# A change to a kernel

A Trainium2 kernel in raw Bass. Each change is traced through the code before it is run; then its result is given, and at the end why.

## The inputs

From the reference program:

~~~python
kernel_name = 'mk_macaron_d1_jaxref_r4_83dea8'
~~~

The reference program's inputs, by name, type and shape:

~~~text
L0_attn_x: float32 [4, 512, 512]
L0_attn_qkv_w: float32 [16, 48]
L0_attn_conv_w0: float32 [8, 1, 3, 3]
L0_attn_conv_b0: float32 [8]
L0_attn_conv_w1: float32 [8, 1, 3, 3]
L0_attn_conv_b1: float32 [8]
L0_attn_proj_w: float32 [16, 16]
L0_attn_proj_b: float32 [16]
L0_attn_ln_w: float32 [16]
L0_attn_ln_b: float32 [16]
L0_ffn_w12: float32 [8, 512, 512]
L0_ffn_w3: float32 [8, 512, 256]
L0_ffn_router_w: float32 [8, 512]
L0_ffn_expert_bias: float32 [8]
L0_ffn_sw1: float32 [2048, 512]
L0_ffn_sw2: float32 [2048, 512]
L0_ffn_sw3: float32 [512, 2048]
~~~

## The kernel

This version passes the check below. Parts that the changes do not touch are left out, as marked.

~~~python
from contextlib import ExitStack
import concourse.bass as bass
from concourse import mybir
ALU = mybir.AluOpType
ACT = mybir.ActivationFunctionType
AX = mybir.AxisListType
F32 = mybir.dt.float32
BF16 = mybir.dt.bfloat16
I32 = mybir.dt.int32
P = 128
EPS = 1e-5
class Count:
    def __init__(self, sem):
        self.sem = sem
# ... lines 15 to 28 left out
def macaron(nc, x, wall, rwT, ebias, qkvw, projw, projb, convw, convb, lnw, lnb, out):
    ROWS, D = x.shape
    NDC = D // P
    E = rwT.shape[1]
    NU = (wall.shape[0] - 1) // 2
    WW = wall.shape[2]
    HC = 256
    KT = HC // P
    NT = ROWS // P
    IMG = 512
    TI = IMG // P
    IMAGES = ROWS // IMG
    NB = (2 * ROWS + E * (P - 1)) // P
    C = qkvw.shape[0]
    H = C // 2
    WL = 8
# ... lines 45 to 49 left out
    GU = 2 * NDC * HC
    W3OFF = GU
    PASSES = ((0, 0), (0, 1), (1, 0))
    UNIT = NU * KT
    UNITS = 2 * IMAGES
    SLOTS_ALL = UNITS * UNIT
    ROUTED_AT = (UNIT + 7, 7 * UNIT + 4)
    assert W3OFF + KT * D == WW and NB == 39 and UNIT == 16 and NU == E and NT == 16
    x1p = nc.dram_tensor("x1p", [ROWS, D], F32).ap()
    x1d = nc.dram_tensor("x1d", [ROWS, D], F32).ap()
    xln2 = nc.dram_tensor("xln2", [ROWS, D], F32).ap()
# ... lines 61 to 67 stand in the diff
    ctx = ExitStack()
    with ctx:
        def sb(name, shape, dt=F32):
            return ctx.enter_context(nc.sbuf_tensor(name, shape, dt))
        banks = [ctx.enter_context(nc.psum_tensor(f"bank{i}", [P, 512], F32)) for i in range(8)]
        psG, psU, psD, psS = banks[0], banks[1], banks[2:6], banks[6:8]
# ... lines 74 to 78 left out
        rows = sb("rows", [P, 9, D])
# ... lines 80 to 83 left out
        ident = sb("ident", [P, P])
# ... lines 85 to 114 left out
        def S(name):
            if name not in sems:
                sems[name] = Count(ctx.enter_context(nc.semaphore(name)))
            return sems[name]
# ... lines 119 to 128 left out
        def words(at, n, dt=F32):
            a = region[:, at:at + n]
            return a if dt == F32 else a.bitcast(dt)
        def T(q):
            return rows[:, q, :]
# ... lines 134 to 167 left out
        def split_part(kind, n):
            cols = slice(0, GU) if kind == "gu" else slice(GU, WW)
# ... lines 170 to 174 left out
        def raw_wait(e, kind, n):
            if n >= NU:
                e.wait_ge(S(f"expert_loaded{n - NU}").sem, 16)
# ... lines 178 to 181 left out
        def act_split(e, kind, n):
            dst, cols = split_part(kind, n)
            raw_wait(e, kind, n)
            if kind == "gu" and 2 <= n < NU:
                e.wait_ge(S("h_u").sem, 2 * n - 2)
# ... lines 187 to 193 left out
            e.activation(dst[:, 0, cols], raw_of(n)[:, cols], ACT.Copy).then_inc(S("w_high").sem, 1)
        def vec_split(e, kind, n):
            dst, cols = split_part(kind, n)
            e.wait_ge(S("w_high").sem, SPLIT_NO[kind, n] + 1)
            e.tensor_tensor(dst[:, 1, cols], raw_of(n)[:, cols], dst[:, 0, cols], ALU.subtract).then_inc(S("w_low").sem, 1)
        def split_done(kind, n):
            return SPLIT_NO[kind, n] + 1
        def load_raw(e, n):
            q = n % 2
            src = wall[2 * n if n < NU else 2 * (n - NU) + 1].rearrange("p w -> p w")
            if 2 <= n < NU or n >= NU + E - 2:
                e.wait_ge(S("w_low").sem, split_done("down", n - 2 if n < NU else n - E))
            if n >= NU:
                e.dma_start(raw_of(n), src).then_inc(S(f"expert_loaded{n - NU}").sem, 16)
                return
            e.dma_start(raw[q][:, 0:GU], src[:, 0:GU]).then_inc(S(f"raw_gu_loaded{q}").sem, 16)
            e.dma_start(raw[q][:, GU:WW], src[:, GU:WW]).then_inc(S(f"raw_down_loaded{q}").sem, 16)
# ... lines 211 to 222 left out
        def load_gu(e, s):
            u, m = s // UNIT, s % UNIT // KT + 2
            w = order_of(u)[m]
            if u == 1:
                e.wait_ge(S(f"split_stored{w % 2}").sem, 16 * NU // 2)
            e.wait_ge(S("h_u").sem, s + 1)
            e.dma_start(wb[:, w % 2, :, 0:GU], wsplit[w, :, :, 0:GU]).then_inc(S(f"gu_loaded{w % 2}").sem, 16)
        def load_down(e, s):
            u, m = s // UNIT, s % UNIT // KT + 2
            w = order_of(u)[m]
            e.wait_ge(S("h_d").sem, 4 * (s + 1))
# ... lines 234 to 314 stand in the diff
                    m = e.matmul(ps[:, 0:E], self.xT32[:, c * P:(c + 1) * P], rw[:, c, :],
                                 start=(c == 0), stop=(c == NDC - 1))
                m.then_inc(S("side_made").sem, 1)
            def act_logits(self, e, ps):
                e.activation(scores[:, self.n % NT, :], ps[:, 0:E], ACT.Copy).then_inc(S("side_read").sem, 1)
# ... lines 320 to 329 left out
        EVACS = [(UNIT, 0, x, x1p, False), (ROUTED_AT[0], 1, x, x1p, False), (2 * UNIT, 1, x1p, x1d, True),
                 (3 * UNIT, 2, x1p, x1d, True), (4 * UNIT, 3, x1p, x1d, True), (5 * UNIT, 0, x2d, x2p, False),
                 (6 * UNIT, 1, x2d, x2p, False), (7 * UNIT, 2, x2d, x2p, False), (ROUTED_AT[1], 3, x2d, x2p, False),
                 (8 * UNIT, 3, None, out, False)]
# ... lines 334 to 340 stand in the diff
                self.v = v
                self.end, self.i, self.src, self.dst, self.ln = EVACS[v]
                self.k = sum(ev[4] for ev in EVACS[:v])
            def tile(self, tt):
                return T((5, 8, 2, 6)[tt] if self.v == LAST else tt)
            def rows(self, tt):
                return slice(self.i * IMG + tt * P, self.i * IMG + (tt + 1) * P)
# ... lines 348 to 358 stand in the diff
                v = self.v
                for tt in range(TI):
                    t = self.tile(tt)
                    if v == LAST:
                        e.wait_ge(S("c_sum").sem, 2 * NT - TI + tt + 1)
                    else:
                        e.wait_ge(S(f"ev_x{tt}").sem, 16 * (v + 1))
                    e.wait_ge(S("h_d").sem, 4 * (self.end - 1) + tt + 1)
                    e.scalar_tensor_tensor(out=t, in0=psD[tt][:], scalar=0.5, in1=t, op0=ALU.mult,
                                           op1=ALU.add).then_inc(S("ev").sem, 1)
                if self.ln:
                    for tt in range(TI):
                        e.wait_ge(S("ev").sem, 4 * v + tt + 1)
# ... lines 372 to 375 left out
            def vec_norm(self, e):
                for tt in range(TI):
                    e.wait_ge(S("ev_rstd").sem, 4 * self.k + tt + 1)
                    e.wait_ge(S(f"ev_stored{tt}").sem, EV_STORED[self.v] - 16)
                    e.tensor_scalar(T(tt), T(tt), mv[:, 4 + tt, 0:1], rstd[:, 4 + tt, :], ALU.subtract,
                                    ALU.mult).then_inc(S("ev_ln").sem, 1)
            def sp_store(self, e):
                for tt in range(TI):
                    e.wait_ge(S("ev").sem, 4 * self.v + tt + 1)
                    e.dma_start(self.dst[self.rows(tt), :], self.tile(tt)).then_inc(S(f"ev_stored{tt}").sem, 16)
            def sp_store_ln(self, e):
                for tt in range(TI):
                    e.wait_ge(S("ev_ln").sem, 4 * self.k + tt + 1)
                    e.dma_start(xln2[self.rows(tt), :], T(tt)).then_inc(S(f"ev_stored{tt}").sem, 16)
        def evacuated(e, v):
            for tt in range(TI):
                e.wait_ge(S(f"ev_stored{tt}").sem, EV_STORED[v])
# ... lines 393 to 401 left out
        class Combine:
# ... lines 403 to 425 left out
            def pool_gather(self, e):
                if self.m % NT == 0:
                    for k in range(NB - 2, NB):
                        e.wait_ge(S(f"y_stored{k % 2}").sem, y_stored(self.f, k))
# ... lines 430 to 434 left out
            def sp_load(self, e):
                self.free(e)
                e.dma_start(self.r, self.src[self.rows, :]).then_inc(S(f"c_x{self.q}").sem, 16)
            def sp_store(self, e):
# ... lines 439 to 441 left out
                e.dma_start(self.dst[self.rows, :], self.r).then_inc(S(f"c_out{self.q}").sem, 16)
                if self.ln:
                    e.wait_ge(S("c_ln").sem, self.m + 1)
                    e.dma_start(xln2[self.rows, :], self.a).then_inc(S(f"c_out{self.q}").sem, 16)
# ... lines 446 to 464 left out
        def gathered(f, k):
            return 16 * (f * (NB // RX) + k // RX + 1)
        def y_stored(f, k):
# ... lines 468 to 472 left out
        def pe_ranks(e, f, ps):
# ... lines 474 to 476 left out
            e.matmul(ps[:, P:P + NT * E], ones[:], msum, start=True, stop=True,
                     skip_group_check=True).then_inc(S("side_made").sem, 1)
        def act_ranks(e, f, ps):
            e.activation(ranked, ps[:, 0:2 * P], ACT.Copy).then_inc(S("side_read").sem, 1)
        def vec_list(e, o, f, k):
# ... lines 482 to 484 left out
            e.wait_ge(S("side_made").sem, piece("list", f, 0) if k else piece("ranks", f))
# ... lines 486 to 497 left out
        def pe_list(e, f, k, ps):
# ... lines 499 to 501 left out
            m.then_inc(S("side_made").sem, 1)
        def vec_idx(e, o, f):
            e.wait_ge(S("side_read").sem, piece("list", f, 1))
# ... lines 505 to 509 left out
        def route(e, o, f):
# ... lines 511 to 528 left out
            def then(ins):
# ... lines 530 to 539 stand in the diff
            for k in range(2):
# ... lines 541 to 574 left out
            e.wait_ge(S("side_read").sem, piece("ranks", f))
# ... lines 576 to 615 left out
        def bias_product(e, ps):
            e.wait_ge(c_in.sem, CONSTS)
            e.matmul(ps[0:1, 0:P], cbcol, projf, start=True, stop=True).then_inc(S("side_made").sem, 1)
# ... lines 619 to 622 left out
        def attention_constants(e, o):
# ... lines 624 to 635 left out
            e.wait_ge(S("side_read").sem, piece("bias", 0))
# ... lines 637 to 659 left out
            yield
# ... lines 661 to 667 stand in the diff
        NORM_SLOT = [b + 2 for b in B_SLOT[:-1]] + [B_SLOT[-1] + 2]
        OUT_AT = [((n + 1, 4), (n + 1, 5)) for n in NORM_SLOT]
# ... lines 670 to 686 stand in the diff
        LIST_SLOT = [s + 4 for s in ROUTE_SLOT]
        assert all(LIST_SLOT[f] + 3 < ROUTED_AT[f] for f in range(2))
        PIECES = [t[ROWS] + ("rows", n, 0) for n, t in enumerate(TILE)]
        PIECES += [t[LOGITS] + ("logits", n, 0) for n, t in enumerate(TILE)]
# ... lines 691 to 701 left out
        PIECE_NO = {p[2:]: k for k, p in enumerate(PIECES)}
        def pieces_at(s, pos):
            return [(k, p[2:]) for k, p in enumerate(PIECES) if p[:2] == (s, pos)]
        def piece(kind, n, m=0):
# ... lines 706 to 713 stand in the diff
        SHARE = {"scores": 2.5, "values": 2.6, "max": 1.5, "sums": 1.3, "merge": 2.8}
# ... lines 715 to 721 stand in the diff
        COMBINE_SLOT = [ROUTED_AT[0] + 2 * (m // 3) + m % 3 // 2 for m in range(8)]
        COMBINE_SLOT += [2 * UNIT + 3 + 2 * (m // 3) + m % 3 // 2 for m in range(8)]
        COMBINE_SLOT += [ROUTED_AT[1] + 2 * (m // 3) + m % 3 // 2 for m in range(NT)]
        WORK_SLOT = []
        for h, (d, b) in enumerate(zip(D_SLOT, B_SLOT)):
            left = [spare(h, s) for s in range(d, b)]
# ... lines 728 to 741 left out
        class Half:
# ... lines 743 to 761 left out
            def sp_load(self, e):
# ... lines 763 to 765 left out
                else:
                    e.wait_ge(S("side_made").sem, piece("out", h - 2, 1))
# ... lines 768 to 774 left out
            def sp_reload(self, e):
                e.wait_ge(S("side_made").sem, piece("qkv", min(self.h + 1, HALVES - 1), WL - 1))
# ... lines 777 to 779 left out
            def sp_store(self, e):
                e.wait_ge(S("side_read").sem, piece("out", self.h, 1))
# ... lines 782 to 784 left out
            def pe_turn(self, e, m, ps):
# ... lines 786 to 790 left out
                mm.then_inc(S("side_made").sem, 1)
            def act_turn(self, e, m, ps):
# ... lines 793 to 797 left out
                e.activation(self.tok[:, m * 512:(m + 1) * 512], ps[:], ACT.Copy).then_inc(S("side_read").sem, 1)
            def pe_qkv(self, e, g, ps):
                e.wait_ge(S("side_read").sem, piece("turn", self.h, g // 4))
                e.matmul(ps[:, 0:3 * P], self.tok[:, g * P:(g + 1) * P], wqkv[:],
                         start=True, stop=True).then_inc(S("side_made").sem, 1)
            def act_qkv(self, e, g, ps):
# ... lines 804 to 811 left out
                e.activation(third[:, :, :, g], ps[:, 5 * n:6 * n].rearrange("p (j c) -> p j c", j=WL),
                             ACT.Copy).then_inc(S("side_read").sem, 1)
# ... lines 814 to 819 left out
            def vec_work(self, e, o, kind, r, k):
                h = self.h
                two = slice(k * 2 * P // 2, (k + 1) * 2 * P // 2)
                if kind == "scores":
                    if r == 0 and k == 0:
                        e.wait_ge(S("side_read").sem, piece("qkv", h, WL - 1))
# ... lines 826 to 865 left out
            def pool_conv(self, e, o, r):
                e.wait_ge(S("t_s").sem, 2 * self.h + r + 1)
                v = self.V[r].rearrange("p (w c b) -> p w b c", w=WL, c=H)
                to = self.K[r].rearrange("p (w b c) -> p w b c", w=WL, b=WL)
# ... lines 870 to 884 left out
            def pe_back(self, e, m, ps):
# ... lines 886 to 890 left out
                mm.then_inc(S("side_made").sem, 1)
            def act_back(self, e, m, ps):
                e.activation(self.back[:, m * 512:(m + 1) * 512], ps[:], ACT.Copy).then_inc(S("side_read").sem, 1)
            def pe_proj(self, e, k, ps):
                if self.h == 0 and k == 0:
                    e.wait_ge(S("bias_moved").sem, 48)
                e.wait_ge(S("side_read").sem, piece("back", self.h, k // 2))
# ... lines 898 to 902 left out
                mm.then_inc(S("side_made").sem, 1)
            def act_proj(self, e, k, ps):
                two = ps[:].rearrange("p (t s c) -> p t s c", s=2, c=C)
                cols = slice(k * 2 * P, (k + 1) * 2 * P)
                e.activation(self.sq[:, cols].rearrange("p (t c) -> p t c", c=C), two[:, :, 0, :], ACT.Square)
                e.activation(self.dl[:, cols].rearrange("p (t c) -> p t c", c=C), two[:, :, 1, :],
                             ACT.Copy).then_inc(S("side_read").sem, 1)
# ... lines 910 to 913 left out
            def vec_spread(self, e, o):
                e.wait_ge(S("side_read").sem, piece("proj", self.h, 3))
# ... lines 916 to 932 left out
            def pe_out(self, e, m, ps):
# ... lines 934 to 938 left out
                mm.then_inc(S("side_made").sem, 1)
            def act_out(self, e, m, ps):
                dst = self.back.rearrange("p (g j) -> p j g", j=WL)[:, 4 * m:4 * m + 4, :]
                e.activation(dst, ps[:].rearrange("p (j g) -> p j g", j=4), ACT.Copy).then_inc(S("side_read").sem, 1)
        def preps(s, stage):
            return [Prep(n) for n in range(2 * NT) if TILE[n][stage] == s]
# ... lines 945 to 948 left out
        def evac_ln_at(s):
            return [Evac(v) for v, at in enumerate(EV_AT) if at + 1 == s and EVACS[v][4]]
        at = [R_QKV]
        def take(n, dt=F32):
            a = words(at[0], n, dt)
            at[0] += n
# ... lines 955 to 976 stand in the diff
                    for v in range(LAST):
                        if s == EV_LOAD[v]:
# ... lines 979 to 985 left out
                    for c in combines(s + 1):
                        if c.m % NT >= WAYS:
# ... lines 988 to 995 stand in the diff
                    if s == 2 * UNIT + 1:
                        e.wait_ge(S("x3_kept").sem, 16)
                        e.wait_ge(S("h_u").sem, 2 * UNIT)
                        e.dma_start(xT[1][:], xT3d).then_inc(S("x_moved").sem, 16)
                    if 0 <= s < UNIT and s % 2 == 0:
# ... lines 1001 to 1003 left out
                    for h in range(HALVES):
# ... lines 1005 to 1007 left out
                            Half(h).sp_reload(e)
# ... lines 1009 to 1018 stand in the diff
                    if s in ROUTED_AT:
# ... lines 1020 to 1022 left out
                evacuated(e, LAST)
                combined(e, KEPT)
            @blk.tensor
            def _(e):
# ... lines 1027 to 1041 left out
                def down(s, tt):
                    w, k = chunk(s), s % 2
                    first, last = s == 0 or s in EV_AT, s + 1 in EV_AT
                    if first and s:
                        e.wait_ge(S("ev").sem, 4 * EV_AT.index(s) + tt + 1)
                    if s in ROUTED_AT and tt >= 2:
                        e.wait_ge(S("r_yo").sem, NB * (ROUTED_AT.index(s) + 1))
# ... lines 1049 to 1061 left out
                def sides(s, pos):
                    for k, (kind, n, m) in pieces_at(s, pos):
                        ps = psS[k % 2]
                        if k >= 2:
                            e.wait_ge(S("side_read").sem, k - 1)
# ... lines 1067 to 1086 left out
                def slot(s):
                    u = s // UNIT
                    if s < 0:
                        for pos in range(6):
# ... lines 1091 to 1097 stand in the diff
                        if s < UNIT:
                            e.wait_ge(S("w_low").sem, split_done("gu", chunk(s)))
                        elif s % UNIT >= 2 * KT:
                            q, v = chunk_loaded(u, s % UNIT // KT)
# ... lines 1102 to 1122 left out
                def flush(s):
                    down_ready(s)
# ... lines 1125 to 1143 stand in the diff
                        for c in range(NDC):
# ... lines 1145 to 1151 stand in the diff
                        m.then_inc(S("r_h").sem, 1)
                    def hidden_T(k):
# ... lines 1154 to 1162 left out
                    def down_of(k):
                        e.wait_ge(S("r_hT").sem, NB * f + k + 1)
                        if k >= 2:
                            e.wait_ge(S("r_yo").sem, NB * f + k - 1)
# ... lines 1167 to 1174 left out
                    e.wait_ge(S("p_slot").sem, f + 1)
                    e.wait_ge(S("w_low").sem, len(SPLITS))
# ... lines 1177 to 1186 stand in the diff
                    hidden_T(NB - 1)
                    down_of(NB - 1)
# ... lines 1189 to 1195 left out
            def _(e):
                def load(dst, src):
                    e.dma_start(dst, src).then_inc(c_in.sem, 16)
                def const_load(k):
# ... lines 1200 to 1211 left out
                        load(projf[part, part], projw)
                    elif k == 9:
# ... lines 1214 to 1219 stand in the diff
                        e.wait_ge(S("side_made").sem, k + 1)
                        if kind == "rows":
                            Prep(n).act_rows(e, ps)
                        elif kind == "logits":
                            Prep(n).act_logits(e, ps)
                        elif kind == "ranks":
                            act_ranks(e, n, ps)
                        elif kind == "list":
                            e.activation(lists[:, m, :], ps[:, 0:2 * NB], ACT.Copy).then_inc(S("side_read").sem, 1)
                        elif kind == "bias":
                            e.activation(bprod[0:1, :], ps[0:1, 0:P], ACT.Copy).then_inc(S("side_read").sem, 1)
# ... lines 1231 to 1240 left out
                def slot(s):
# ... lines 1242 to 1252 left out
                    if s >= 0:
                        e.wait_ge(S("h_mul").sem, s + 1)
                        if s >= 2:
                            e.wait_ge(S("h_d").sem, 4 * (s - 1))
# ... lines 1257 to 1262 stand in the diff
                    if s == BIAS_SLOT + len(BIAS_STEPS):
# ... lines 1264 to 1272 left out
                    for f in range(2):
                        if s == SIGMOID_SLOT[f]:
# ... lines 1275 to 1285 stand in the diff
                            e.wait_ge(S("r_mul").sem, NB * f + k - 1)
                        e.activation(sg[k % 2], psH[k % 2][:, 0:HC], ACT.Silu).then_inc(S("r_silu").sem, 1)
# ... lines 1288 to 1290 left out
                        e.activation(hb[k % 2][:, 0, :], hf[k % 2], ACT.Copy).then_inc(S("r_hbh").sem, 1)
                    def result(k):
                        e.wait_ge(S("r_y").sem, NB * f + k + 1)
# ... lines 1294 to 1303 stand in the diff
                    result(NB - 1)
# ... lines 1305 to 1309 left out
            def _(e):
# ... lines 1311 to 1318 left out
                def other_constants():
# ... lines 1320 to 1329 left out
                    o.do(e.affine_select(out=tri[:], in_=ones[:], pattern=[[1, P]], compare_op=ALU.is_gt,
                                         fill=0.0, base=0, channel_multiplier=-1))
                    o.sync()
                    e.engine_nop().then_inc(c_zero.sem, 1)
                def gather_rows(f, k):
                    if k == 0:
# ... lines 1336 to 1342 stand in the diff
                def slot(s):
                    if s >= 0 and s not in ROUTED_AT:
                        e.wait_ge(S("h_hi").sem, s + 1)
                        e.tensor_tensor(hs[:, s % 2, 1, :], sgh[:, s % 2, :], hs[:, s % 2, 0, :],
                                        ALU.subtract).then_inc(S("h_lo").sem, 1)
# ... lines 1348 to 1379 left out
            def _(e):
                o = Own(e, own["dve"])
# ... lines 1382 to 1389 stand in the diff
                        e.tensor_tensor(sgh[:, s % 2, :], psU[:], sgh[:, s % 2, :], ALU.mult).then_inc(S("h_mul").sem, 1)
                    if s in ROUTED_AT:
                        e.wait_ge(S("h_hi").sem, s + 1)
                        e.tensor_tensor(hs[:, s % 2, 1, :], sgh[:, s % 2, :], hs[:, s % 2, 0, :],
                                        ALU.subtract).then_inc(S("h_lo").sem, 1)
                    for ev in evac_after(s):
                        ev.vec_sum(e, o)
# ... lines 1397 to 1404 stand in the diff
                        p.vec_stats(e, o)
                    for p in preps(s, NORMED):
                        if TILE[p.n][STATS] == s:
                            p.vec_norm(e)
                    for c in combines(s):
                        c.vec_sum(e, o)
# ... lines 1411 to 1416 stand in the diff
                        k = s - ROUTE_SLOT[f]
# ... lines 1418 to 1437 left out
                    for h in range(HALVES):
                        if s == NORM_SLOT[h]:
# ... lines 1440 to 1449 stand in the diff
                            e.wait_ge(S("r_hbl").sem, NB * f + k - 1)
                        e.tensor_tensor(hf[k % 2], psH[k % 2][:, HC:2 * HC], sg[k % 2], ALU.mult).then_inc(
                            S("r_mul").sem, 1)
                        e.wait_ge(S("r_hbh").sem, NB * f + k + 1)
                        e.tensor_tensor(hb[k % 2][:, 1, :], hf[k % 2], hb[k % 2][:, 0, :],
                                        ALU.subtract).then_inc(S("r_hbl").sem, 1)
                    def hidden_T(k):
                        e.wait_ge(S("r_HT").sem, NB * f + k + 1)
# ... lines 1458 to 1467 stand in the diff
                    hidden_T(NB - 1)
# ... lines 1469 to 1473 left out
def kernel(L0_attn_x, L0_attn_qkv_w, L0_attn_conv_w0, L0_attn_conv_b0, L0_attn_conv_w1, L0_attn_conv_b1, L0_attn_proj_w,
# ... lines 1475 to 1480 left out
    B, R, D = L0_attn_x.shape
    E = L0_ffn_w12.shape[0]
    NU = L0_ffn_sw1.shape[0] // 256
# ... lines 1484 to 1512 left out
~~~

## The check

Each version is built for the chip and then run in the instruction-level simulator with its race detector on. The run must end, and the outputs must be finite and agree with the reference within bounds. A version can fail by a data race, a semaphore race, a deadlock, NaN or inf, wrong values, a read of memory that it has not written, or a refusal by the build. The simulator fills memory that was never written with NaN and refuses most reads of bytes that still belong to an earlier tile. The race detector takes semaphore waits and drains, with what follows from them, as order. Queue order serves between TensorE's matmuls and transposes, except in the row-tile case below; on another engine it does not order a compute instruction's write after an earlier compute instruction's read, whatever the distance. It also counts as data races, when nothing orders them, two engines on one PSUM bank and 32-partition quadrant, reads included; two matmuls from different row tiles of one tiling mode into one bank and quadrant; and two Pool instructions in which different Q7 cores both read or both write the same 16 partitions, the cores being counted from each operand's start partition. A wait on an engine's compute instruction covers its earlier compute instructions. Most reads of SBUF or PSUM bytes last written under another tensor's name are refused, padding included.

## Change 1, to the kernel above

~~~diff
--- before.py
+++ after.py
@@ -61,7 +61,7 @@
     attd = nc.dram_tensor("attd", [ROWS, D], F32).ap()
     x2d = nc.dram_tensor("x2d", [ROWS, D], F32).ap()
     x2p = nc.dram_tensor("x2p", [ROWS, D], F32).ap()
-    xnd = nc.dram_tensor("xnd", [ROWS, D], F32).ap()
+    xnd = nc.dram_tensor("xnd", [ROWS, 2 * D], BF16).ap()
     sorted_y = nc.dram_tensor("sorted_y", [NB * P, D], F32).ap()
     xT3d = nc.dram_tensor("xT3d", [P, 2, NDC, IMG], BF16).ap()
     wsplit = nc.dram_tensor("wsplit", [NU, P, 2, WW], BF16).ap()
@@ -234,81 +234,95 @@
             e.dma_start(wb[:, w % 2, :, GU:WW], wsplit[w, :, :, GU:WW]).then_inc(S(f"down_loaded{w % 2}").sem, 16)
         def reload_after(s):
             return s >= UNIT and s % 2 == 1 and s % UNIT < UNIT - 2 * KT
-        def kept(n):
-            return 16 * (n // 2 + 1)
         def tile_slot(n):
             return TILE_SLOT[n]
         def row_of(n):
             t = n % NT
             return slice(t * P, (t + 1) * P)
+        def crossed(e, n):
+            e.wait_ge(S(f"p_xt{n % 4}").sem, 16 * (n // 4 + 1))
+        def kept(e, n):
+            e.wait_ge(S(f"p_kept{n % 4}").sem, 16 * (n // 4 + 1))
         class Prep:
             def __init__(self, n):
                 self.n, self.f, self.i, self.tt = n, n // NT, n % NT // TI, n % TI
                 self.j = n - NT
                 self.q = n % 2
-                self.xr = T(4 + self.q) if self.f else T(n % 4)
-                self.xc = T(6 + self.q)
+                self.low_rows = self.f and self.tt >= 2
+                base = 0 if self.low_rows else 4
+                self.xr = T(base + self.q) if self.f else T((0, 1, 2, 3, 6, 7)[n % 6])
+                self.xc = T(base + 2 + self.q) if self.f else self.xr
+                self.parts = T(base + self.q).bitcast(BF16)
                 self.xT32 = T(8)
                 self.to = XT[IMAGES * self.f + self.i]
                 self.cols = slice(self.tt * P, (self.tt + 1) * P)
+            def parts_free(self, e):
+                last = self.n - (4 if self.j >= 4 else 2)
+                if self.low_rows and self.j < 4:
+                    evacuated(e, 3)
+                elif last >= 0:
+                    kept(e, last)
+                    crossed(e, last)
             def sp_load(self, e):
                 n = self.n
                 if not self.f:
-                    if n >= 4:
-                        e.wait_ge(S("p_xc").sem, n - 3)
-                    e.dma_start(self.xr, x[row_of(n), :]).then_inc(S(f"x_loaded{n % 4}").sem, 16)
+                    if n >= 6:
+                        e.wait_ge(S("p_lo").sem, n - 5)
+                        e.wait_ge(S("side_made").sem, piece("rows", n - 6))
+                    e.dma_start(self.xr, x[row_of(n), :]).then_inc(S(f"x_loaded{n % 6}").sem, 16)
                     return
                 if self.tt == 0:
                     e.wait_ge(S("t_stored").sem, HALF_MOVES * (2 * self.i + 2))
-                if self.j >= 2:
-                    e.wait_ge(S(f"p_x2st{self.q}").sem, 16 * (self.j // 2))
-                e.wait_ge(S("p_xc").sem, n - 1)
-                e.dma_start(self.xr, x1d[row_of(n), :]).then_inc(S(f"p_rows{self.q}").sem, 16)
-                e.wait_ge(S("side_made").sem, piece("rows", n - 2))
-                e.wait_ge(S(f"p_kept{self.q}").sem, kept(n - 2))
-                e.dma_start(self.xc, attd[row_of(n), :]).then_inc(S(f"p_rows{self.q}").sem, 16)
+                if self.low_rows:
+                    evacuated(e, 3 + self.i)
+                self.parts_free(e)
+                e.dma_start(self.xr, x1d[row_of(n), :]).then_inc(S(f"p_rows{self.tt}").sem, 16)
+                if self.j >= 4:
+                    e.wait_ge(S("side_made").sem, piece("rows", n - 4))
+                    e.wait_ge(S("p_lo").sem, n - 3)
+                e.dma_start(self.xc, attd[row_of(n), :]).then_inc(S(f"p_rows{self.tt}").sem, 16)
             def sp_store(self, e):
                 if self.f:
                     e.wait_ge(S("p_x2").sem, self.j + 1)
-                    e.dma_start(x2d[row_of(self.n), :], self.xr).then_inc(S(f"p_x2st{self.q}").sem, 16)
-                e.wait_ge(S("p_xc").sem, self.n + 1)
-                e.dma_start(xnd[row_of(self.n), :], self.xc).then_inc(S(f"p_kept{self.q}").sem, 16)
+                    e.dma_start(x2d[row_of(self.n), :], self.xr).then_inc(S(f"p_x2st{self.tt}").sem, 16)
+            def sp_cross(self, e):
+                e.wait_ge(S("p_lo").sem, self.n + 1)
+                if self.f and self.tt == 0 and self.i < IMAGES - 1:
+                    e.wait_ge(S("h_u").sem, UNIT * (self.i + 2 + 1))
+                e.dma_start(self.to.rearrange("p a c r -> p (a c) r")[:, :, self.cols], self.parts,
+                            transpose=True).then_inc(S(f"p_xt{self.tt}").sem, 16)
+                e.dma_start(xnd[row_of(self.n), :], self.parts).then_inc(S(f"p_kept{self.tt}").sem, 16)
             def vec_stats(self, e, o):
                 n, q = self.n, self.q
                 if self.f:
-                    e.wait_ge(S(f"p_rows{q}").sem, 32 * (self.j // 2 + 1))
+                    e.wait_ge(S(f"p_rows{self.tt}").sem, 32 * (self.j // 4 + 1))
                     e.tensor_tensor(self.xr, self.xr, self.xc, ALU.add).then_inc(S("p_x2").sem, 1)
                     e.wait_ge(S("p_x2").sem, self.j + 1)
                 else:
-                    e.wait_ge(S(f"x_loaded{n % 4}").sem, 16 * (n // 4 + 1))
+                    e.wait_ge(S(f"x_loaded{n % 6}").sem, 16 * (n // 6 + 1))
                 row_stats(e, o, self.xr, q, "p_var")
             def pool_rstd(self, e):
                 pool_root(e, self.q, "p_var", "p_rstd", self.n)
             def vec_norm(self, e):
-                n = self.n
-                if not self.f and n >= 2:
-                    e.wait_ge(S("side_made").sem, piece("rows", n - 2))
-                    e.wait_ge(S(f"p_kept{self.q}").sem, kept(n - 2))
-                e.wait_ge(S("p_rstd").sem, n + 1)
+                e.wait_ge(S("p_rstd").sem, self.n + 1)
                 e.tensor_scalar(self.xc, self.xr, mv[:, self.q, 0:1], rstd[:, self.q, :], ALU.subtract,
                                 ALU.mult).then_inc(S("p_xc").sem, 1)
+            def act_high(self, e):
+                e.wait_ge(S("p_xc").sem, self.n + 1)
+                self.parts_free(e)
+                if self.f:
+                    e.wait_ge(S(f"p_x2st{self.tt}").sem, 16 * (self.j // 4 + 1))
+                e.activation(self.parts[:, 0:D], self.xc, ACT.Copy).then_inc(S("p_hi").sem, 1)
+            def vec_low(self, e):
+                e.wait_ge(S("p_hi").sem, self.n + 1)
+                e.tensor_tensor(self.parts[:, D:2 * D], self.xc, self.parts[:, 0:D], ALU.subtract).then_inc(S("p_lo").sem, 1)
             def pe_rows(self, e, ps):
                 e.wait_ge(S("p_xc").sem, self.n + 1)
                 for c in range(NDC):
                     m = e.transpose(ps[:, c * P:(c + 1) * P], self.xc[:, c * P:(c + 1) * P], ident[:])
                 m.then_inc(S("side_made").sem, 1)
             def act_rows(self, e, ps):
-                if self.n:
-                    e.wait_ge(S("p_lo").sem, self.n)
-                if self.f and self.tt == 0 and self.i < IMAGES - 1:
-                    e.wait_ge(S("h_u").sem, UNIT * (self.i + 2 + 1))
-                e.activation(self.xT32, ps[:], ACT.Copy)
-                e.activation(self.to[:, 0, :, self.cols], ps[:].rearrange("p (c r) -> p c r", c=NDC),
-                             ACT.Copy).then_inc(S("side_read").sem, 1)
-            def vec_low(self, e):
-                e.wait_ge(S("side_read").sem, piece("rows", self.n))
-                e.tensor_tensor(self.to[:, 1, :, self.cols], self.xT32.rearrange("p (c r) -> p c r", c=NDC),
-                                self.to[:, 0, :, self.cols], ALU.subtract).then_inc(S("p_lo").sem, 1)
+                e.activation(self.xT32, ps[:], ACT.Copy).then_inc(S("side_read").sem, 1)
             def pe_logits(self, e, ps):
                 e.wait_ge(S("side_read").sem, piece("rows", self.n))
                 for c in range(NDC):
@@ -334,7 +348,7 @@
         EV_AT = [ev[0] for ev in EVACS]
         EV_STORED = [16 * (v + 1 + sum(ev[4] for ev in EVACS[:v + 1])) for v in range(len(EVACS))]
         EV_LOAD = [at - 5 for at in EV_AT]
-        EV_LOAD[1], EV_LOAD[2], EV_LOAD[8] = EV_AT[1] - 4, EV_AT[2] - 2, EV_AT[8] - 3
+        EV_LOAD[0], EV_LOAD[1], EV_LOAD[2], EV_LOAD[8] = UNIT - 2, EV_AT[1] - 4, EV_AT[2] - 2, EV_AT[8] - 3
         LAST = len(EVACS) - 1
         class Evac:
             def __init__(self, v):
@@ -348,11 +362,17 @@
             def sp_load(self, e):
                 v = self.v
                 if v == 0:
-                    e.wait_ge(S("p_xc").sem, NT)
+                    e.wait_ge(S("p_lo").sem, NT)
+                    e.wait_ge(S("side_made").sem, piece("rows", NT - 1))
                 elif v in (2, 3):
                     combined(e, NT // 2 * (v - 1))
                 else:
                     evacuated(e, v - 1)
+                if 4 <= v < 8:
+                    for n in range(NT + 4 * (v - 4) + 2, NT + 4 * (v - 3)):
+                        kept(e, n)
+                        crossed(e, n)
+                        e.wait_ge(S("side_made").sem, piece("rows", n))
                 for tt in range(TI):
                     e.dma_start(T(tt), self.src[self.rows(tt), :]).then_inc(S(f"ev_x{tt}").sem, 16)
             def vec_sum(self, e, o):
@@ -530,10 +550,11 @@
                 o.do(ins)
                 o.sync()
             e.wait_ge(S("p_sc").sem, f + 1)
-            for q in range(2):
-                e.wait_ge(S(f"p_kept{q}").sem, kept(16 * f + 14 + q))
+            for n in range(NT * f + 12, NT * f + NT):
+                kept(e, n)
+                crossed(e, n)
                 if f:
-                    e.wait_ge(S(f"p_x2st{q}").sem, 16 * 8)
+                    e.wait_ge(S(f"p_x2st{n % 4}").sem, 16 * IMAGES)
             yield
             then(e.tensor_tensor(sel, scores[:], over_e(eb[:]), ALU.add))
             yield
@@ -661,7 +682,7 @@
         HALF_MOVES = 16 * 8
         BIAS_SLOT, BIAS_STEPS = UNIT - 4, (5, 5, 4, 4)
         CONST_SLOT = 1
-        LOADED, STATS, NORMED, ROWS, LOGITS = range(5)
+        LOADED, STATS, NORMED, HIGH, ROWS, LOGITS = range(6)
         D_SLOT = [ROUTED_AT[0] + 6 + 35 * h // 4 for h in range(HALVES)]
         LOAD_SLOT = [ROUTED_AT[0] + 1, ROUTED_AT[0] + 5] + [d - 4 for d in D_SLOT[2:]]
         B_SLOT = D_SLOT[1:] + [D_SLOT[-1] + 8]
@@ -670,17 +691,17 @@
         TILE = []
         for n in range(NT):
             at = n - 7 if n < 4 else n - 4
-            loaded = None if n < 4 else TILE[n - 4][NORMED] + 1
-            TILE.append((loaded, at, at + 1, (at + 2, 0), (at + 2, 3 if n < 4 else 4)))
+            rows_at, logits_at = ((n // 2, 3 * (n % 2)), (n // 2, 3 * (n % 2) + 2)) if n < 4 else ((at + 2, 0), (at + 2, 4))
+            TILE.append((n - 5 if n >= 6 else None, at, at + 1, at + 2, rows_at, logits_at))
         for i in range(IMAGES):
             ready = OUT_AT[2 * i + 1][1][0] + 1
             if i < IMAGES - 1:
-                for k, at in enumerate((ready + 1, ready + 2, ready + 4, ready + 5)):
-                    TILE.append((at - 1 if k else ready, at, at + 1, (at + 2, 0), (at + 2, 4)))
+                for at in (ready + 1, ready + 2, ready + 3, ready + 4):
+                    TILE.append((at - 1, at, at + 1, at + 2, (at + 2, 0), (at + 2, 4)))
             else:
                 for at in (ready + 1, ready + 2):
-                    TILE.append((at, at, at, (at + 1, 1), (at + 1, 2)))
-                    TILE.append((at, at, at, (at + 1, 3), (at + 1, 5)))
+                    TILE.append((at - 1, at, at, at + 1, (at + 1, 1), (at + 1, 2)))
+                    TILE.append((at - 1, at, at, at + 1, (at + 1, 3), (at + 1, 5)))
         START = TILE[0][STATS]
         SIGMOID_SLOT = [TILE[NT * f + NT - 1][LOGITS][0] for f in range(2)]
         ROUTE_SLOT = [s + 1 for s in SIGMOID_SLOT]
@@ -706,8 +727,6 @@
             return PIECE_NO[kind, n, m] + 1
         def pieces_before(s):
             return sum(p[0] < s for p in PIECES)
-        def lows_at(s, early):
-            return [n for n, t in enumerate(TILE) if t[ROWS][0] == s and (t[ROWS][1] == 0) == early]
         WORKS = [("scores", 0, x) for x in range(4)] + [("max", 0, 0)] + [("scores", 1, x) for x in range(4)] + [
             ("max", 1, 0), ("sums", 0, 0)] + [("values", 0, x) for x in range(4)] + [("sums", 1, 0)] + [
             ("values", 1, x) for x in range(4)] + [("merge", 0, 0)]
@@ -715,7 +734,7 @@
         PE_SHARE = {"rows": 0.7, "logits": 0.6, "turn": 0.7, "qkv": 0.65, "back": 0.7, "proj": 1.2, "out": 0.7}
         def spare(h, s):
             left = 7.5 - 0.8 + sum(PE_SHARE.get(p[2], 1.0) for p in PIECES if p[0] == s)
-            left -= sum(2.2 * (t[STATS] == s) + 0.6 * (t[NORMED] == s) + 0.7 * (t[ROWS][0] == s) for t in TILE)
+            left -= sum(2.2 * (t[STATS] == s) + 0.6 * (t[NORMED] == s) + 0.7 * (t[HIGH] == s) for t in TILE)
             left -= 7.0 * (s in NORM_SLOT) + 2.8 * (s in EV_AT)
             left -= sum((1.5 + 2.0 * (m < TI)) * (at == s) for m, at in enumerate(COMBINE_SLOT))
             return max(left, 0.5)
@@ -955,22 +974,19 @@
             assert at[0] <= R_SMALL
             return a
         RX = 3
-        xs = [take(D) for _ in range(RX)]
-        xsT = [take(D, BF16).rearrange("p (a n) -> p a n", a=2) for _ in range(2)]
+        xs = [take(D, BF16) for _ in range(RX)]
+        xsT = [take(D, BF16) for _ in range(RX)]
         sg = [take(HC) for _ in range(2)]
         hf = [take(HC) for _ in range(2)]
         hb = [take(HC, BF16).rearrange("p (a n) -> p a n", a=2) for _ in range(2)]
         hT = [take(HC, BF16).rearrange("p (a k n) -> p a k n", a=2, k=KT) for _ in range(2)]
         yo = [take(D) for _ in range(2)]
-        psH, psX, psHT, psY = banks[0:2], banks[6], banks[7][:].bitcast(BF16)[:, 0:2 * HC], banks[4:6]
+        psH, psHT, psY = banks[0:2], banks[7][:].bitcast(BF16)[:, 0:2 * HC], banks[4:6]
         with nc.Block() as blk:
             @blk.sync
             def _(e):
-                for n in range(4):
+                for n in range(6):
                     Prep(n).sp_load(e)
-                load_raw(e, 0)
-                load_raw(e, 1)
-                load_raw(e, NU)
                 def slot(s):
                     for p in preps(s, LOADED):
                         p.sp_load(e)
@@ -988,8 +1004,13 @@
                             c.sp_load(e)
                     for p in preps(s, NORMED):
                         p.sp_store(e)
+                    for p in preps(s, HIGH):
+                        p.sp_cross(e)
+                    if s == -1:
+                        load_raw(e, NU)
                     if s == UNIT:
-                        e.wait_ge(S("p_lo").sem, NT)
+                        for n in range(NT - 4, NT):
+                            crossed(e, n)
                         e.wait_ge(S("h_u").sem, UNIT)
                         e.dma_start(xT[0][:], wide(0)).then_inc(S("x_moved").sem, 16)
                         e.dma_start(xT3d, wide(WIDE)).then_inc(S("x3_kept").sem, 16)
@@ -1009,10 +1030,24 @@
                         if s == OUT_AT[h][1][0]:
                             Half(h).sp_store(e)
                 def routed(f):
+                    def rows_T(k):
+                        e.wait_ge(S(f"rows_gathered{k % RX}").sem, gathered(f, k))
+                        if k >= RX:
+                            e.wait_ge(S("r_h").sem, NB * f + k - RX + 1)
+                        e.dma_start(xsT[k % RX].rearrange("p (c n) -> p c n", c=2 * NDC), xs[k % RX],
+                                    transpose=True).then_inc(S(f"r_T{k % RX}").sem, 16)
+                    def store(k):
+                        e.wait_ge(S("r_yo").sem, NB * f + k + 1)
+                        e.dma_start(sorted_y[k * P:(k + 1) * P, :], yo[k % 2]).then_inc(S(f"y_stored{k % 2}").sem, 16)
+                    for k in range(RX):
+                        rows_T(k)
                     Evac(8 if f else 1).sp_store(e)
                     for k in range(NB):
-                        e.wait_ge(S("r_yo").sem, NB * f + k + 1)
-                        e.dma_start(sorted_y[k * P:(k + 1) * P, :], yo[k % 2]).then_inc(S(f"y_stored{k % 2}").sem, 16)
+                        if k + RX < NB:
+                            rows_T(k + RX)
+                        if k:
+                            store(k - 1)
+                    store(NB - 1)
                     for m in range(WAYS):
                         Combine(NT * f + m).sp_load(e)
                 for s in range(START, SLOTS_ALL):
@@ -1091,7 +1126,8 @@
                             sides(s, pos)
                         return
                     if s % UNIT == 0:
-                        e.wait_ge(S("p_lo").sem, 4 * (u + 1))
+                        for n in range(4 * u, 4 * u + 4):
+                            crossed(e, n)
                         if u in (2, 3):
                             e.wait_ge(S("x_moved").sem, 16 * (u - 1))
                     if s % 2 == 0:
@@ -1125,19 +1161,11 @@
                     for tt in range(TI):
                         down(s, tt)
                 def routed(f):
-                    def rows_T(k):
-                        q = k % RX
-                        e.wait_ge(S(f"rows_gathered{q}").sem, gathered(f, k))
-                        if k >= 1:
-                            e.wait_ge(S("r_lo").sem, NB * f + k)
-                        for c in range(NDC):
-                            m = e.transpose(psX[:, c * P:(c + 1) * P], xs[q][:, c * P:(c + 1) * P], ident[:])
-                        m.then_inc(S("r_T").sem, 1)
                     def words_of(k, wp, at):
                         return wr[:, bass.ds(expert[k], 1), wp, at:at + D].rearrange("p o w -> p (o w)")
                     def up(k, between):
                         expert[k] = e.value_load(bexp[0:1, f, k:k + 1], min_val=0, max_val=E - 1)
-                        e.wait_ge(S("r_lo").sem, NB * f + k + 1)
+                        e.wait_ge(S(f"r_T{k % RX}").sem, gathered(f, k))
                         if k >= 2:
                             e.wait_ge(S("r_mul").sem, NB * f + k - 1)
                         n = 0
@@ -1145,7 +1173,7 @@
                             if c == NDC // 2:
                                 between()
                             for wp, xp in PASSES:
-                                m = e.matmul(psH[k % 2][:], xsT[k % 2][:, xp, c * P:(c + 1) * P],
+                                m = e.matmul(psH[k % 2][:], xsT[k % RX][:, xp * D + c * P:xp * D + (c + 1) * P],
                                              words_of(k, wp, c * D), start=(n == 0),
                                              stop=(n == 3 * NDC - 1))
                                 n += 1
@@ -1177,10 +1205,7 @@
                     e.wait_ge(S("side_read").sem, pieces_before(ROUTED_AT[f]))
                     e.wait_ge(S("h_mul").sem, ROUTED_AT[f])
                     e.wait_ge(S("ev").sem, 4 * (8 if f else 1) + 4)
-                    rows_T(0)
                     for k in range(NB):
-                        if k + 1 < NB:
-                            rows_T(k + 1)
                         up(k, lambda: hidden_T(k - 1) if k else None)
                         if k:
                             down_of(k - 1)
@@ -1214,6 +1239,9 @@
                         load(pbf[0:1, :], projb)
                         load(cbcol, convb)
                 e.dma_start(rw[:], rwT.rearrange("(c p) e -> p c e", p=P)).then_inc(S("router_loaded").sem, 16)
+                e.wait_ge(S("x_loaded0").sem, 16)
+                load_raw(e, 0)
+                load_raw(e, 1)
                 def sides(s, pos):
                     for k, (kind, n, m) in pieces_at(s, pos):
                         ps = psS[k % 2]
@@ -1257,6 +1285,8 @@
                         e.activation(hs[:, s % 2, 0, :], sgh[:, s % 2, :], ACT.Copy).then_inc(S("h_hi").sem, 1)
                         if reload_after(s):
                             load_gu(e, s)
+                    for p in preps(s, HIGH):
+                        p.act_high(e)
                     for kind, n in splits_at(s):
                         act_split(e, kind, n)
                     const_load(s - CONST_SLOT)
@@ -1275,11 +1305,6 @@
                             e.wait_ge(S("side_read").sem, piece("logits", NT * (f + 1) - 1))
                             e.activation(scores[:], scores[:], ACT.Sigmoid).then_inc(S("p_sc").sem, 1)
                 def routed(f):
-                    def rows_hi(k):
-                        e.wait_ge(S("r_T").sem, NB * f + k + 1)
-                        if k >= 2:
-                            e.wait_ge(S("r_h").sem, NB * f + k - 1)
-                        e.activation(xsT[k % 2][:, 0, :], psX[:], ACT.Copy).then_inc(S("r_hi").sem, 1)
                     def hidden(k):
                         e.wait_ge(S("r_h").sem, NB * f + k + 1)
                         if k >= 2:
@@ -1294,10 +1319,7 @@
                         if k >= 2:
                             e.wait_ge(S(f"y_stored{k % 2}").sem, y_stored(f, k - 2))
                         e.activation(yo[k % 2], psY[k % 2][:], ACT.Copy).then_inc(S("r_yo").sem, 1)
-                    rows_hi(0)
                     for k in range(NB):
-                        if k + 1 < NB:
-                            rows_hi(k + 1)
                         hidden(k)
                         if k:
                             result(k - 1)
@@ -1336,7 +1358,7 @@
                         e.wait_ge(S("idx_ready").sem, f + 1)
                         e.wait_ge(S("w_low").sem, len(SPLITS))
                     if k >= RX:
-                        e.wait_ge(S("r_T").sem, NB * f + k - RX + 1)
+                        e.wait_ge(S(f"r_T{k % RX}").sem, gathered(f, k - RX))
                     e.indirect_dma_start(out=xs[k % RX], out_offset=None, in_=xnd,
                                          in_offset=bass.IndirectOffsetOnAxis(ap=idxs[:, k:k + 1], axis=0)
                                          ).then_inc(S(f"rows_gathered{k % RX}").sem, 16)
@@ -1382,8 +1404,9 @@
                 e.wait_ge(S("ident_ready").sem, 1)
                 routing = [None, None]
                 def slot(s):
-                    for n in lows_at(s, True):
-                        Prep(n).vec_low(e)
+                    if s < 0:
+                        for p in preps(s, HIGH):
+                            p.vec_low(e)
                     if s >= 0:
                         e.wait_ge(S("h_silu").sem, s + 1)
                         e.wait_ge(S("h_u").sem, s + 1)
@@ -1397,8 +1420,6 @@
                     for p in preps(s, NORMED):
                         if TILE[p.n][STATS] < s:
                             p.vec_norm(e)
-                    for n in lows_at(s, False):
-                        Prep(n).vec_low(e)
                     for ev in evac_ln_at(s):
                         ev.vec_norm(e)
                     for p in preps(s, STATS):
@@ -1411,6 +1432,9 @@
                     for c in combines(s):
                         if c.ln:
                             c.vec_norm(e)
+                    if s >= 0:
+                        for p in preps(s, HIGH):
+                            p.vec_low(e)
                     for kind, n in splits_at(s):
                         vec_split(e, kind, n)
                     for f in range(2):
@@ -1440,10 +1464,6 @@
                             Half(h).vec_finish(e, o)
                 def routed(f):
                     Evac(8 if f else 1).vec_sum(e, o)
-                    def rows_lo(k):
-                        e.wait_ge(S("r_hi").sem, NB * f + k + 1)
-                        e.tensor_tensor(xsT[k % 2][:, 1, :], psX[:], xsT[k % 2][:, 0, :],
-                                        ALU.subtract).then_inc(S("r_lo").sem, 1)
                     def hidden(k):
                         e.wait_ge(S("r_silu").sem, NB * f + k + 1)
                         if k >= 2:
@@ -1458,10 +1478,7 @@
                         if k >= 2:
                             e.wait_ge(S("r_y").sem, NB * f + k - 1)
                         e.tensor_copy(hT[k % 2].rearrange("p a k n -> p (a k n)"), psHT).then_inc(S("r_hT").sem, 1)
-                    rows_lo(0)
                     for k in range(NB):
-                        if k + 1 < NB:
-                            rows_lo(k + 1)
                         if k:
                             hidden_T(k - 1)
                         hidden(k)
~~~

### Trace

1. The hunks in order.
 - `xnd` becomes [ROWS, 2D] BF16.
 - `Prep` gets new slots in `rows`, a bf16 pair `parts`, and new `parts_free`, `sp_cross` (DMA transpose into XT, store to `xnd`) and `act_high`. Semaphores `p_kept*`, `p_rows*`, `p_x2st*` and `x_loaded*` are re-indexed; `p_xt*` and `p_hi` are new.
 - `EV_LOAD[0]` becomes UNIT - 2, and `Evac.sp_load` waits on more.
 - The waits in `route` are re-indexed.
 - A `HIGH` stage enters `TILE`, with new slot numbers; `lows_at` goes, and `spare` counts `HIGH`.
 - `xs`/`xsT` become three bf16 slots each; `psX` goes.
 - SP gets six first loads, a later `load_raw(NU)`, `sp_cross` per slot, and `rows_T` in `routed`.
 - PE waits on `crossed` and `r_T*` and loses its row transposes in `routed`.
 - ACT takes `load_raw` 0 and 1 and `act_high`, and loses `rows_hi`.
 - Pool's gather waits on `r_T*`.
 - DVE places `vec_low` anew and loses `rows_lo`.

2. Shapes. The whole [P, 512] `ps` is copied into a D-wide `xT32`, so D = 512 and NDC = 4. `parts` is [128, 1024] bf16, and the transpose destination is [128, 8, 128] in 2-byte elements in SBUF. The Trainium skill's DMA page asks for HWDGE, a 2-byte dtype, a partition count that is a multiple of 16 and an SBUF destination, all met. Every transpose here is issued from SP, so there is one transposing stream. The gather writes 1024 bf16 per row into `xs`, matching an `xnd` row. The high half is columns 0:512 and the low half 512:1024, and PE reads `xp * D + c * P`, which agrees.

3. First router pass, f = 0. Rows lie in T(0,1,2,3,6,7) and parts in T(4), T(5). Tile 0 has STATS -7, NORMED -6, HIGH -5, and its rows piece is at (0, 0). Tile 6 is loaded at slot 1 into T(0) after `p_lo` >= 1 and the rows piece of tile 0. Is `parts` overwritten early? Tile 2's `act_high` calls `parts_free`: last = 0, so it waits for `p_kept0` and `p_xt0` at 16; both DMA reads are done. Evac 0 loads T(0..3) at slot 14, with `p_lo` >= 16 and the rows piece of tile 15 (HIGH and ROWS at 13). This closes.

4. Routed pipeline. SP's `rows_T(k)` waits for gather k, and for k >= 3 for `r_h` of k - 3, PE's last read of that `xsT` slot. Pool's gather k waits for `r_T` of k - 3 before it overwrites `xs`. NB / RX = 13, so each semaphore gains 13 * 16 per pass, as `gathered` counts. In SP's trip k, `rows_T(k + 3)` needs `up(k)`; that needs `hidden(k - 1)`, before which ACT runs `result(k - 3)`, which needs the store of k - 5. SP issued that store in trip k - 4. No circle here.

5. Second pass, slot arithmetic. D_SLOT = 23 + 6 + 35h//4 gives 29, 37, 46, 55, 64, 72, 81, 90. B_SLOT is 37, 46, 55, 64, 72, 81, 90, 98, and NORM_SLOT 39, 48, 57, 66, 74, 83, 92, 100. `ready` is NORM_SLOT[2i + 1] + 2: 50, 68, 85, 102 for images 0 to 3.

6. Low rows for images 0 to 2 (`tt` 2 and 3) have at = ready + 3 and ready + 4, loaded one slot earlier, and HIGH = at + 2.
 - Image 0: tiles 18, 19 loaded at 52, 53; HIGH 55, 56.
 - Image 1: tiles 22, 23 loaded at 70, 71; HIGH 73, 74.
 - Image 2: tiles 26, 27 loaded at 87, 88; HIGH 90, 91.
 - Image 3: tiles 30, 31 loaded at 103; HIGH 105.
 Their loads wait `evacuated(e, 3 + i)`, evacuations at slots 48, 64, 80 and 96, each earlier. The loads do not block.

7. Within such a tile, `parts` shares T(q) with `xr`. `act_high` waits `p_xc` (the norm has read `xr`) and `p_x2st{tt}` at 16 * (j//4 + 1) (the store has read it). That closes the alias.

8. Does the next evacuation wait on something SP has already issued? `Evac.sp_load` for 4 <= v < 8 waits kept and crossed of n in `range(NT + 4 * (v - 4) + 2, NT + 4 * (v - 3))`. EV_LOAD = at - 5.
 - v = 4: load at 59, tiles 18, 19, HIGH 56 at the latest. Good.
 - v = 5: load at 75, tiles 22, 23, HIGH 74. Good by one slot.
 - v = 6: EV_AT = 96, load at 91, tiles 26, 27. Tile 27 has HIGH = 91, the same slot.
 - v = 7: load at 107, tiles 30, 31, HIGH 105. Good.

9. Order inside SP's slot 91. `for v in range(LAST): if s == EV_LOAD[v]:` stands before `for p in preps(s, NORMED): p.sp_store(e)`, and `for p in preps(s, HIGH): p.sp_cross(e)` follows that. The body under the `if` is left out, though its condition names the load slot and `Evac.sp_load` has no other printed place. So SP meets `Evac(6).sp_load` first, and in it `kept(e, 27)`: `p_kept3` >= 16 * (27 // 4 + 1) = 112.

10. Who raises `p_kept3`? Only `sp_cross` of tiles with `tt` = 3: tiles 3, 7, 11, 15, 19, 23, 27 and 31. Before slot 91's HIGH loop six have run, giving 96. The seventh is tile 27's own `sp_cross`, on the same SP stream after the wait. Could another engine issue it? `sp_cross` is printed only in the SP block. The wait for 112 therefore stands in front of the only DMA that can bring 112. The same holds for `p_xt3`.

11. Could tile 27's HIGH be another number? TILE for i < 3 is `(at - 1, at, at + 1, at + 2, ...)` with at = 85 + 4 = 89, so HIGH = 91. EV_LOAD overrides only entries 0, 1, 2 and 8, so entry 6 stays 91. With SP stopped, Evac 6's rows are never loaded: DVE's `vec_sum` needs `ev_x` for v = 6, and PE's `down` behind it on `ev` would wait.

12. Remaining places. ACT's early `load_raw` waits `x_loaded0` >= 16, filled by SP's first load; it closes. PE's `crossed` for units 0 to 3 names tiles 4u to 4u + 3, and for u >= 4 tiles 16 and up, the f = 1 tiles; it closes. Combine's slots in `rows` are left out and are not judged.

13. Weighing. The certain fault on every schedule is SP waiting at slot 91 for a DMA it would issue later in that slot. No earlier race or illegal operand showed in the printed lines; the rest of the doubt is the hidden body under `if s == EV_LOAD[v]`. The forecast is that the run stops in a deadlock.

Verdict before the run: it deadlocks (chance of passing: 6 in 100).

### Result

The version deadlocked.

~~~text
DeadlockException: Deadlock detected!
simulate(): machine quiescent with 18 timeline(s) still parked — deadlock:
  core 0 I-10465: parked on SemWait { wait: SyncWait { sync_type: semaphore, id: 117, ant_name: Some("p_xt3"), wait_mode: sem_ge_imm, wait_value: Some(112), wait_reg: None }, receive_overhead_ns: 12 }
  core 0 I-18059: parked on SemWait { wait: SyncWait { sync_type: semaphore, id: 183, ant_name: Some("h_g"), wait_mode: sem_ge_imm, wait_value: Some(97), wait_reg: None }, receive_overhead_ns: 8 }
  core 0 I-19475: parked on SemWait { wait: SyncWait { sync_type: semaphore, id: 204, ant_name: Some("h_hi"), wait_mode: sem_ge_imm, wait_value: Some(97), wait_reg: None }, receive_overhead_ns: 35 }
[cut]
~~~

## Trying a fix

Steps 8 to 11 found this fault. The wait parked on `p_xt3` for 112 is `crossed(e, 27)` in `Evac(6).sp_load` at slot 91, before tile 27's `sp_cross`. The waits for 97 on `h_g` and `h_hi` belong to slot 96, which needs evacuation 6; the rest is cut.

~~~diff
--- before.py
+++ after.py
@@ -350,4 +350,5 @@
         EV_LOAD = [at - 5 for at in EV_AT]
         EV_LOAD[0], EV_LOAD[1], EV_LOAD[2], EV_LOAD[8] = UNIT - 2, EV_AT[1] - 4, EV_AT[2] - 2, EV_AT[8] - 3
+        EV_LOAD[6] = EV_AT[6] - 4
         LAST = len(EVACS) - 1
         class Evac:
~~~

`EV_LOAD[6]` becomes 92, so SP issues tile 27's `sp_cross` in slot 91 before it waits for it, the same one-slot distance as evacuation 5 has. Its rows piece is at slot 91 too, and evacuation 6 needs the rows only at slot 96. Evacuation 7 at 107 already follows HIGH 105. The remaining risk is a hidden fault in the later slots or the second routed pass, which the stopped run never reached. Chance of passing: 77 in 100.

The patched version passed the check.

The pass confirms that slot 92 frees SP; the patched version was not run on a chip. The patch cures the circular wait, keeps every wait and gives up one slot of load lead. The try misreads `p_xt3`: for tile 27 SP meets `kept(e, n)` before `crossed(e, n)`, so it parks on `p_kept3`. Nor does `h_g` at 97 show a need for evacuation 6: PE's `crossed(e, n)` at slot 96 likely holds it. The line that raises `h_g` is left out.

## Why change 1 failed

One engine's stream cannot pass its own wait, so a wait that only a DMA from the same stream can satisfy must stand after the statement that issues that DMA. The rule comes from the code.

The parked wait in the message is likely PE's: on entering slot 96 its `crossed` loop runs over tiles 24 to 27.

Before the change, `Evac(6)` loaded at slot 91 too, but waited only `evacuated(e, v - 1)`: second-pass tiles lay in T(4) to T(7), apart from the T(0) to T(3) that it fills.

On a chip the kernel would hang too (not run); the Trainium skill's page on debugging hangs lists unsatisfiable waits as a cause.

The trace in hindsight. The forecast was right and so was the cause; steps 8 to 10 decided it, and their slots and counts hold when recounted. Step 11 is false in "PE's `down` behind it on `ev`": PE likely stops earlier, at `crossed` for tile 27 on entering slot 96, as the parked `p_xt3` suggests. Its words on DVE's `vec_sum` rest on `evac_after`, which is left out. Step 9 rested on the left-out body under `if s == EV_LOAD[v]`; the patched version, which alters only that slot number and passes, bears it out. Step 8's one-slot margin for v = 5 is borne out by the same run.

To carry over. When a statement gains waits on DMAs that the same engine issues, compute both slots for every index: the DMA must not be issued in a later slot than the wait, and where the slots coincide the slot body must reach the issuing statement first.
